# A change to a kernel

A Trainium2 kernel in raw Bass. Each change is traced through the code before it is run; then its result is given, and at the end why.

## The inputs

From the reference program:

~~~python
kernel_name = 'mk_flamingo_gated_d1_seqx_r8_20ba4e'
~~~

The reference program's inputs, by name, type and shape:

~~~text
x: float32 [1, 1024, 128]
ctx_768: float32 [1, 6404, 96]
g_xattn: float32 [1]
g_ffn: float32 [1]
L0_xattn_Wq: float32 [128, 128]
L0_xattn_bq: float32 [128]
L0_xattn_Wk: float32 [96, 128]
L0_xattn_bk: float32 [128]
L0_xattn_Wv: float32 [96, 128]
L0_xattn_bv: float32 [128]
L0_ffn_W1: float32 [8, 128, 512]
L0_ffn_b1: float32 [8, 512]
L0_ffn_W2: float32 [8, 512, 128]
L0_ffn_b2: float32 [8, 128]
L0_ffn_Wr: float32 [128, 8]
L0_ffn_br: float32 [8]
~~~

## The kernel

This version passes the check below. Parts that the changes do not touch are left out, as marked.

~~~python
import itertools
from contextlib import ExitStack
import concourse.bass as bass
from concourse import mybir
F32 = mybir.dt.float32
F32R = mybir.dt.float32r
I32 = mybir.dt.int32
U32 = mybir.dt.uint32
ALU = mybir.AluOpType
ACT = mybir.ActivationFunctionType
AX = mybir.AxisListType
P = 128
BANK = 512
BLOCK_TILES = [2, 3, 3]
NB = len(BLOCK_TILES)
FIRST_TILE = [sum(BLOCK_TILES[:b]) for b in range(NB)]
NATURAL_GROUP = 8
WINDOW = 4
# ... lines 19 to 41 left out
POOL_LO_FROM = 14
STAGE_UNITS = 12
SECOND_ROW_UNIT = 11
TURNED_BY_VECTOR = 9
# ... lines 46 to 51 stand in the diff
        skip_runtime_bounds_check_because="the row is a count of experts held to E - 1, times a constant")[1])
def attention_experts(nc, x, ctx, g_xattn, g_ffn, wq, bq, wk, bk, wv, bv, w1, b1, w2, b2, wr, br, out):
    _, NTOK, D = x.shape
    _, NKEY, C = ctx.shape
    HID = wq.shape[1]
    E, _, H = w1.shape
    NT = NTOK // P
    FULL = NKEY // P
    TAIL = NKEY - FULL * P
    NC = FULL + 1
    CA = C + 1
    NG = -(-NC // NATURAL_GROUP)
    NW = -(-NC // WINDOW)
    UNITS = -(-NC // 2)
    HC = H // P
    FU = E * HC
    PLACED = FIRST_TILE[-1]
    PLACED_LAST = NB - 2
    SLOT_TILES = (TOP * PLACED * P + E * (P - 1)) // P
    LOADS = -(-SLOT_TILES // LOAD_GROUP) * LOAD_GROUP
    SPAN_TILES = BLOCK_TILES[-1]
    SPAN = SPAN_TILES * P
    SCALE = float(HID) ** -0.5
    MAXN = max(BLOCK_TILES) * P
    assert D == P and HID == P and H == HC * P and sum(BLOCK_TILES) == NT and TAIL > 0 and C == 96 and SPAN <= BANK
    assert NB == 3 and E * P <= 3 * SPAN
    xv = x.rearrange("a (p t) d -> p (a t) d", t=NT)
    outv = out.rearrange("a (p t) d -> p (a t) d", t=NT)
# ... lines 80 to 84 left out
    def unit_chunks(i):
        return range(2 * i, min(2 * i + 2, NC))
    NMAX = -(-NKEY // BANK)
    assert NMAX == NW and WINDOW * P == BANK and NB == 3
# ... lines 89 to 92 left out
    PASS = [2 * BANK] * (ROUNDS - 1) + [BANK]
# ... lines 94 to 96 left out
    SLOTS = [(r, t, key, min(PASS[r], ROUND_KEYS[r][1] - key), ROUND_AT[r] + w)
             for r in range(ROUNDS) for w, key in enumerate(range(*ROUND_KEYS[r], PASS[r])) for t in range(BLOCK_TILES[ROUND_BLOCK[r]])]
    SLOTS_UNTIL = [sum(PLACES[k] * BLOCK_TILES[ROUND_BLOCK[k]] for k in range(r + 1)) for r in range(ROUNDS)]
    MAX_UNIT = UNITS - 3
    ROW_UNIT = UNITS - 1
    FIRST_BLOCK_PASSES = [0, 1, 1, 0, 1, 1, 1, 1, 1, 1, 1, 0, 1, 1, 1, 2, 2, 2, 2, 2, 2, 2, 2, 1, 0, 0]
    assert len(FIRST_BLOCK_PASSES) == UNITS
# ... lines 104 to 115 left out
    def split_unit(e):
        last_chunk = ((e + 1) * H - 1) // C
        return last_chunk // 2
# ... lines 119 to 124 stand in the diff
        ctx_both = sb("ctx_both", [P, 2, NC * CA], F32R)
        ctx_hi, ctx_lo = ctx_both[:, 0, :], ctx_both[:, 1, 0:NC * C]
        ctxT_hi = sb("ctxT_hi", [P, NC * P], F32R)
        ctxT_lo = sb("ctxT_lo", [P, NC * P], F32R)
        ch = ctx_hi.rearrange("p (j c) -> p j c", c=CA)
        cl = ctx_lo.rearrange("p (j c) -> p j c", c=C)
        w1_hi = ctxT_hi[:, 0:E * H]
        w1_lo = ctxT_lo[:, 0:E * H]
        w2_hi = ctx_hi[:, 0:E * H].rearrange("p (e c d) -> p e c d", e=E, d=D)
        w2_lo = ctx_lo[:, 0:E * H].rearrange("p (e c d) -> p e c d", e=E, d=D)
        w2_both = ctx_both[:, :, 0:E * H]
        w_raw = sb("w_raw", [P, W_RING, 2, H])
        W_SLOTS = W_RING + (NC * C) // (2 * H)
# ... lines 138 to 145 left out
        wq_sb = sb("wq_sb", [P, HID])
        wk_sb = sb("wk_sb", [CA, HID])
        wkqT = sb("wkqT", [HID, CA + P])
# ... lines 149 to 151 left out
        wv_sb = sb("wv_sb", [CA, HID + 1])
# ... lines 153 to 157 left out
        br_sb = sb("br_sb", [P, E])
        gates = sb("gates", [P, 2])
        tanh_g = sb("tanh_g", [P, 2])
# ... lines 161 to 173 stand in the diff
        drop = sb("drop", [CA, P * BLOCK_TILES[0]])
        pmax = sb("pmax", [P, NT, NMAX])
        nmax = sb("nmax", [P, NT])
        ex_hi = sb("ex_hi", [P, P_RING, 2 * MAXN], F32R)
        ex_lo = sb("ex_lo", [P, P_RING, 2 * MAXN], F32R)
# ... lines 179 to 186 stand in the diff
        le = sb("le", [P, NT, E])
        cmp_gt = sb("cmp_gt", [P, 3, E, E])
        cmp_eq = sb("cmp_eq", [P, 3, E, E])
        rank = sb("rank", [P, NT, E])
        esum = sb("esum", [P, NT])
        einv = sb("einv", [P, NT])
        picked = sb("picked", [P, NT, E])
        psumw = sb("psumw", [P, NT])
# ... lines 195 to 216 stand in the diff
        fetched = w_raw[:, :, :, :].rearrange("p r k n -> p (r k n)")[:, 0:PLACED * TOP * P].rearrange(
            "p (t k n) -> p t k n", k=TOP, n=P)
        xs_hi = sb("xs_hi", [P, 2, P], F32R)
# ... lines 220 to 222 left out
        chosen = sb("chosen", [P, TOP, PLACED, E])
        both = sb("both", [P, PLACED, E])
        offset = sb("offset", [P, PLACED + 1, E])
        ahead = sb("ahead", [P, PLACED + 1, PLACED])
        ahead_rows = sb("ahead_rows", [P, PLACED + 1, E, PLACED])
        full = sb("full", [P, PLACED])
        full_i = sb("full_i", [P, PLACED], I32)
        nth = sb("nth", [P, SLOT_TILES])
        nth_i = sb("nth_i", [P, SLOT_TILES], I32)
        filled = sb("filled", [P, E, PLACED])
# ... lines 233 to 237 left out
        picked_place = sb("picked_place", [P, TOP, PLACED, E])
        slot = sb("slot", [P, TOP, PLACED], U32)
        gain_of = sb("gain_of", [P, TOP, PLACED, E])
        gain = sb("gain", [P, TOP, PLACED])
        last_gain = sb("last_gain", [P, SPAN_TILES])
        r_dram = nc.dram_tensor("routing", [E, SPAN], F32).ap()
        x_slots = nc.dram_tensor("x_slots", [SLOT_TILES * P, D], F32).ap()
        y_slots = nc.dram_tensor("y_slots", [SLOT_TILES * P, D], F32).ap()
        ps = stack.enter_context(nc.psum_tensor("ps", [P, 8, BANK], F32))
        UNIT_BANKS = [ps[:, 0:2, :], ps[:, 2:4, :]]
        MPAIR = ps[:, 4:6, :]
        UB = [ps[:, 6, :], ps[:, 7, :]]
# ... lines 250 to 263 left out
        qk_made, q_lo_ready = sem("qk_made"), sem("q_lo_ready")
        ctx_turned, ctxT_hi_ready, ctxT_f_ready, ctxT_lo_ready = sem("ctx_turned"), sem("ctxT_hi_ready"), sem("ctxT_f_ready"), sem("ctxT_lo_ready")
# ... lines 266 to 269 left out
        scores_ready, ex_ready, lo_ready, ex_used = sem("scores_ready"), sem("ex_ready"), sem("lo_ready"), sem("ex_used")
        pool_lo_ready = sem("pool_lo_ready")
# ... lines 272 to 274 left out
        below_ready, tables_ready, slots_zeroed, zeroes_in = sem("below_ready"), sem("tables_ready"), sem("slots_zeroed"), sem("zeroes_in")
        chosen_ready, rows_counted, columns_ready, slots_ready, gain_ready = sem("chosen_ready"), sem("rows_counted"), sem("columns_ready"), sem("slots_ready"), sem("gain_ready")
        bias_1_in, bias_2_in = sem("bias_1_in"), sem("bias_2_in")
        rows_placed = [sem(f"rows_placed{r}") for r in range(PLACES_UNDER_WAY)]
        rows_fetched = [sem(f"rows_fetched{r}") for r in range(FETCHES_UNDER_WAY)]
        xs_in = [sem(f"xs_in{r}") for r in range(X_RING)]
# ... lines 281 to 285 left out
        first_summed, placed_ready = sem("first_summed"), sem("placed_ready")
        h_made, h_ready, h_lo_ready, h_used = sem("h_made"), sem("h_ready"), sem("h_lo_ready"), sem("h_used")
        r_stored, y_scaled, y_added = sem("r_stored"), sem("y_scaled"), sem("y_added")
# ... lines 289 to 294 stand in the diff
            return slice(FIRST_TILE[b], FIRST_TILE[b] + BLOCK_TILES[b])
        def span(b):
            return slice(FIRST_TILE[b] * P, (FIRST_TILE[b] + BLOCK_TILES[b]) * P)
# ... lines 298 to 303 left out
        assert NW == TURNED_BY_VECTOR + 4
        def row_bank(r):
            return UB[1] if r == 1 else MPAIR[:, 0, :]
        def unit_scores(u, js):
            b = u // UNITS
            n = width(b)
            if b == 0:
                return ps[:, u % 2, 0:len(js) * n].rearrange("p (k n) -> p k n", n=n)
            return UNIT_BANKS[(u + 1) % 2][:, 0:len(js), 0:n]
# ... lines 313 to 318 left out
        assert UNITS % 2 == 0 and SLOTS_UNTIL[0] % 2 == 0 and 2 * width(0) == BANK
        POOL_LO = range(POOL_LO_FROM, UNITS)
        def wait_lo(engine, u):
            if u in POOL_LO:
                engine.wait_ge(pool_lo_ready, u - POOL_LO.start + 1)
            else:
                engine.wait_ge(lo_ready, u + 1 - (len(POOL_LO) if u >= UNITS else 0))
        def all_landed(engine, landed):
            for r in range(len(landed)):
                engine.wait_ge(landed[r], 16 * len(range(r, TOP * PLACED, len(landed))))
        def ex_whole(u, js, n):
            return shared[:, E * P + (u % P_RING) * 2 * P * BLOCK_TILES[0]:][:, 0:len(js) * n].rearrange("p (k n) -> p k n", n=n)
# ... lines 331 to 334 left out
        assert max(POST_FIRST.values()) < UNITS and max(POST_PLACED.values()) < UNITS and max(POST_LAST.values()) < SLOT_TILES
        LAST_TILES = slice(FIRST_TILE[-1], NT)
# ... lines 337 to 353 left out
        bounds = list(itertools.accumulate([NB1 * E, NB1 * E * E, NB1 * E, NB1, PLACED, E, PLACED * E, TOP * PLACED, E], initial=0))
# ... lines 355 to 361 left out
        slot_f = CHOICE[:, bounds[7]:bounds[8]].rearrange("p (k t) -> p k t", t=PLACED)
        end_of = CHOICE[:, bounds[8]:bounds[9]]
        assert bounds[9] <= BANK
# ... lines 365 to 370 left out
        HID_AT = [2 * H, 2 * H + SPAN, 2 * H + 2 * SPAN, H]
        assert H_RING == 4 and SPAN <= H and 2 * H + 3 * SPAN <= P_RING * 2 * MAXN
        def hid(buf, u):
            at = HID_AT[u % H_RING]
            return buf[:, :, :].rearrange("p r n -> p (r n)")[:, at:at + SPAN]
        assert NB * UNITS % 2 == 0
        block = stack.enter_context(nc.Block())
        @block.sync
        def _(sync):
            sync.dma_start(tok[:, tiles(0), :], xv[:, tiles(0), :]).then_inc(x_in, 16)
            sync.dma_start(wk_sb[0:C, :], wk).then_inc(small_in, 16)
            sync.dma_start(wk_sb[C:CA, :], bk.rearrange("(a h) -> a h", a=1)).then_inc(small_in, 16)
            for g in range(NG):
                js = group_chunks(g)
                whole = min(js[-1] + 1, FULL)
                sync.dma_start(raw[:, js[0]:whole, :], ctxv[:, js[0]:whole, :]).then_inc(ctx_in[g], 16)
                if g == 0:
                    later = slice(BLOCK_TILES[0], NT)
# ... lines 389 to 391 left out
            sync.dma_start(wv_sb[0:C, 0:HID], wv).then_inc(w_consts_in, 16)
            sync.dma_start(wv_sb[C:CA, 0:HID], bv.rearrange("(a h) -> a h", a=1)).then_inc(w_consts_in, 16)
            sync.dma_start(wr_sb[:, :], wr).then_inc(w_consts_in, 16)
            sync.dma_start(br_sb[:, :], br.rearrange("(a e) -> a e", a=1).partition_broadcast(P)).then_inc(w_consts_in, 16)
            sync.dma_start(gates[:, 0:1], g_xattn.rearrange("(a e) -> a e", a=1).partition_broadcast(P)).then_inc(w_consts_in, 16)
# ... lines 397 to 408 stand in the diff
                if e >= W_SLOTS:
                    sync.wait_ge(w_lo_ready, e - W_SLOTS + 1)
                slot, landed = weights_slot(e), w_in[e % W_SLOTS]
                sync.dma_start(slot[:, 0, :], w1[e]).then_inc(landed, 16)
                sync.dma_start(slot[:, 1, :].rearrange("p (c d) -> p c d", d=D),
                               w2[e].rearrange("(c p) d -> p c d", p=P)).then_inc(landed, 16)
            for pair in range(E // 2):
# ... lines 416 to 422 left out
                for e in range(2 * pair, 2 * pair + 2):
                    row = b1[e:e + 1, :].partition_broadcast(P).rearrange("p a n -> p (a n)")
                    sync.dma_start(bias_1[:, e * H:(e + 1) * H], row).then_inc(bias_1_in, 16)
            def fetch_routing(e):
# ... lines 427 to 430 left out
                row = r_dram[e:e + 1, :].partition_broadcast(P).rearrange("p a n -> p (a n)")
                sync.dma_start(r_b[:, e % 2, :], row).then_inc(r_b_in[e % 2], 16)
            def load_slots(j):
                if j == 0:
# ... lines 435 to 440 stand in the diff
                sync.dma_start(y_slots[j * P:(j + 1) * P, :], ys[:, j % Y_RING, 0, :]).then_inc(ys_stored[j % Y_RING], 16)
            for j in range(SLOT_TILES):
                load_slots(j)
# ... lines 444 to 450 left out
            sync.wait_ge(placed_ready, PLACED)
            sync.dma_start(outv[:, 0:PLACED, :], result[:, 0:PLACED, :]).then_inc(out_done, 16)
# ... lines 453 to 456 left out
        def _(pool):
# ... lines 458 to 472 left out
            def normalize(k):
                which, b = k // NB, k % NB
                pool.wait_ge(rstd_ready, k + 1)
                for t in range(FIRST_TILE[b], FIRST_TILE[b] + BLOCK_TILES[b]):
                    last = nc.gpsimd.tensor_scalar(norm[:, t, :], tok[:, t, :], mv[:, which, t, 0:1],
# ... lines 478 to 481 left out
            last = TURNED_BY_VECTOR * BANK
            step(nc.gpsimd.memset(ctxT_hi[C:CA, last:NKEY].bitcast(F32), 1.0))
            step(nc.gpsimd.memset(ctxT_hi[C:CA, NKEY:NC * P].bitcast(F32), 0.0))
            nc.gpsimd.memset(ch[:, 0:FULL, C].bitcast(F32), 1.0)
            step(nc.gpsimd.memset(ch[:, FULL, C:CA].bitcast(F32), 0.0))
            nc.gpsimd.memset(ch[0:TAIL, FULL, C:CA].bitcast(F32), 1.0).then_inc(ones_ready, 1)
# ... lines 488 to 490 left out
            def split_ctxT(w):
                js = window_chunks(w)
                n = len(js) * P
                keys = slice(js[0] * P, js[0] * P + n)
                pool.wait_ge(ctxT_f_ready, w + 1)
                nc.gpsimd.tensor_tensor(ctxT_lo[0:C, keys], ctxT_f[w % len(ctxT_f)][0:C, 0:n],
                                        ctxT_hi[0:C, keys].bitcast(F32), ALU.subtract).then_inc(ctxT_lo_ready, 1)
            def split_ctx(g):
                js = group_chunks(g)
                hi = ch[:, js[0]:js[-1] + 1, 0:C]
                pool.wait_ge(ctx_in[g], 16 if js[-1] < FULL else 32)
                nc.gpsimd.tensor_copy(hi, raw[:, js[0]:js[-1] + 1, :]).then_inc(ctx_hi_ready, 1)
                pool.wait_ge(ctx_hi_ready, g + 1)
                nc.gpsimd.tensor_tensor(cl[:, js[0]:js[-1] + 1, :], raw[:, js[0]:js[-1] + 1, :],
# ... lines 505 to 518 left out
            for u in POOL_LO:
                js = unit_chunks(u)
# ... lines 521 to 523 left out
                nc.gpsimd.tensor_tensor(ex_pair(ex_lo, u % P_RING, js, n), ex_whole(u, js, n),
                                        ex_pair(ex_hi, u % P_RING, js, n).bitcast(F32), ALU.subtract).then_inc(pool_lo_ready, 1)
            pool.wait_ge(pool_lo_ready, len(POOL_LO))
            pool.wait_ge(row_ready, 2)
            nc.gpsimd.tensor_tensor(drop[C:CA, :], q_second[C:CA, :].bitcast(F32), q_hi[C:CA, span(0)].bitcast(F32),
# ... lines 529 to 531 left out
            step(nc.gpsimd.memset(wv_sb[:, HID:HID + 1], 0.0))
            nc.gpsimd.memset(wv_sb[C:CA, HID:HID + 1], 1.0).then_inc(column_ready, 1)
# ... lines 534 to 542 left out
            nc.gpsimd.affine_select(out=ahead[:, :, :], in_=ahead[:, :, :], compare_op=ALU.is_gt, fill=0.0,
                                    base=0, pattern=[[1, PLACED + 1], [-1, PLACED]], channel_multiplier=0)
            nc.gpsimd.memset(expert_of[:, :], 0.0)
            nc.gpsimd.iota(full_i[:, :], [[P, PLACED]], base=0, channel_multiplier=0)
            step(nc.gpsimd.iota(nth_i[:, :], [[1, SLOT_TILES]], base=0, channel_multiplier=0))
# ... lines 548 to 554 stand in the diff
            def split_weights(e):
                pool.wait_ge(w1_hi_ready, e + 1)
                first = nc.gpsimd.tensor_tensor(w1_lo[:, e * H:(e + 1) * H], weights_slot(e)[:, 0, :],
# ... lines 558 to 566 left out
            def place_rows(t):
                for k in range(TOP):
# ... lines 569 to 571 left out
                    nc.gpsimd.indirect_dma_start(x_slots[:, :], bass.IndirectOffsetOnAxis(ap=slot[:, k, t:t + 1], axis=0),
                                                 norm[:, t, :], None).then_inc(rows_placed[r], 16)
# ... lines 574 to 577 left out
            pool.wait_ge(zeroes_in, 16)
            for t in range(PLACED):
                place_rows(t)
            pool.wait_ge(columns_ready, 1)
            pool.wait_ge(bias_2_in, 16)
            def sum_slots(j):
# ... lines 584 to 589 left out
                nc.gpsimd.tensor_tensor(half, half, bias_2[:, bass.ds(at, P)], ALU.add).then_inc(ys_summed, 1)
# ... lines 591 to 618 left out
        def _(act):
# ... lines 620 to 628 left out
            def copy_ctxT_hi(w):
                js = window_chunks(w)
# ... lines 631 to 635 left out
                nc.scalar.copy(ctxT_hi[0:rows_, js[0] * P:js[0] * P + n],
                               window_bank(w)[0:rows_, 0:n]).then_inc(ctxT_hi_ready, 1)
            def copy_ctxT_whole(w):
                n = len(window_chunks(w)) * P
                nc.scalar.copy(ctxT_f[w][0:C, 0:n], window_bank(w)[0:C, 0:n]).then_inc(ctxT_f_ready, 1)
            def copy_x(b):
                act.wait_ge(x_turned, b + 1)
                nc.scalar.copy(xT[:, span(b)], x_home(b)[:, 0:width(b)]).then_inc(x_copied, 1)
# ... lines 644 to 665 left out
            def beside_first_block(i):
# ... lines 667 to 672 left out
                if i == 3:
                    nc.scalar.copy(q_second[0:C, :], q_hi[0:C, span(0)].bitcast(F32)).then_inc(q_second_ready, 1)
# ... lines 675 to 678 left out
            def post(b, i):
                n = width(b)
                if step_at(b, i, "u_copy"):
                    act.wait_ge(ex_used, (b + 1) * UNITS)
                    n_u = n if b else 2 * n
                    nc.scalar.copy(u_sb[:, 0:n_u], UB[b % 2][0:CA, 0:n_u]).then_inc(u_copied, 1)
                if step_at(b, i, "first_copy"):
                    act.wait_ge(first_projected, 1)
                    nc.scalar.activation(first_share, UB[0][:, N0 * (HID + 1):N0 * (HID + 2)], ACT.Exp)
                    nc.scalar.copy(first_proj, UB[0][:, 0:N0 * (HID + 1)].rearrange("p (t h) -> p t h", h=HID + 1)).then_inc(first_copied, 1)
# ... lines 689 to 693 left out
                if step_at(b, i, "normalize_last"):
                    nc.scalar.activation(norm[:, NT - 1, :], tok[:, NT - 1, :], ACT.Identity, bias=lean[:, NT - 1:NT],
                                         scale=rstd[:, 1, NT - 1:NT]).then_inc(norm_ready, 1)
                if step_at(b, i, "turn"):
# ... lines 698 to 700 left out
                    nc.scalar.copy(xT[:, span(b)], UB[b % 2][:, 0:n]).then_inc(x_copied, 1)
# ... lines 702 to 709 left out
            def round_first(e):
                act.wait_ge(scores_ready, (NB - 1) * UNITS + ((e + 1) * HC - 1) // 2 + 1)
                act.wait_ge(w_in[e % W_SLOTS], 32 * (e // W_SLOTS + 1))
                nc.scalar.copy(w1_hi[:, e * H:(e + 1) * H], weights_slot(e)[:, 0, :]).then_inc(w1_hi_ready, 1)
            def round_second(e):
                act.wait_ge(ex_used, (NB - 1) * UNITS + split_unit(e) + 1)
                nc.scalar.copy(w2_hi[:, e, :, :].rearrange("p c d -> p (c d)"), weights_slot(e)[:, 1, :]).then_inc(w2_hi_ready, 1)
            def round_slots(j):
                act.wait_ge(xs_turned, j + 1)
                if j >= 2:
                    act.wait_ge(hs_made, j - 1)
                nc.scalar.copy(xs_hi[:, j % 2, :], xs_bank(j)).then_inc(xs_hi_ready, 1)
            for b in range(NB):
                n = width(b)
                for i in range(UNITS):
                    u = b * UNITS + i
                    js = unit_chunks(i)
                    act.wait_ge(scores_ready, u + 1)
# ... lines 728 to 730 left out
                    scores = unit_scores(u, js)
                    nc.scalar.activation(ex_pair(ex_hi, u % P_RING, js, n), scores, ACT.Exp)
                    if u == POOL_LO.start:
                        act.wait_ge(ctxT_lo_ready, TURNED_BY_VECTOR)
                    whole = ex_whole(u, js, n) if u in POOL_LO else scores
# ... lines 736 to 740 left out
                    if b == NB - 1:
# ... lines 742 to 746 left out
                        for j, unit in enumerate(FIRST_SLOTS):
                            if i == unit:
                                round_slots(j)
            def rectify_slots(j):
                act.wait_ge(hs_turned, j + 1)
                if j < 2:
                    act.wait_ge(ex_used, NB * UNITS - 2 + j)
# ... lines 754 to 761 left out
            def rectify(u):
# ... lines 763 to 766 left out
                elif u == H_RING - 1:
                    act.wait_ge(ys_made, SLOT_TILES - 1)
                src = bank_of_hidden(u)[:, 0:SPAN]
# ... lines 770 to 779 stand in the diff
            rectify_slots(SLOT_TILES - 1)
            rectify(0)
            copy_slots(SLOT_TILES - 2)
# ... lines 783 to 788 left out
            for columns_ in (slice(0, P), slice(P, SPAN)):
# ... lines 790 to 794 left out
        def _(dve):
# ... lines 796 to 809 left out
            def split_q(b):
                dve.wait_ge(q_hi_ready, b + 1)
                nc.vector.scalar_tensor_tensor(out=q_lo[:, span(b)], in0=UB[1][0:C, 0:width(b)],
                                               scalar=bias_col[0:C, :],
                                               in1=q_hi[0:C, span(b)].bitcast(F32), op0=ALU.add,
                                               op1=ALU.subtract).then_inc(q_lo_ready, 1)
# ... lines 816 to 825 left out
            def row_max(r):
                b = ROUND_BLOCK[r]
                dve.wait_ge(max_row, r + 1)
                row = q_second[C:CA, :] if r == 1 else q_hi[C:CA, span(b)]
                ins = nc.vector.tensor_tensor(row, row_bank(r)[C:CA, 0:width(b)], q_hi[C:CA, span(b)].bitcast(F32), ALU.add)
                ins.then_inc(row_ready, 1)
            def split_window(w):
                js = window_chunks(w)
                keys = slice(js[0] * P, js[0] * P + len(js) * P)
                dve.wait_ge(ctxT_hi_ready, w + 1)
# ... lines 836 to 839 left out
            nc.vector.memset(flat(UNIT_BANKS[1])[C:CA, :], 1.0).then_inc(psum_ones, 1)
# ... lines 841 to 994 left out
            def split_slots(j):
                dve.wait_ge(xs_hi_ready, j + 1)
                nc.vector.tensor_tensor(xs_lo[:, j % 2, :], xs_bank(j), xs_hi[:, j % 2, :].bitcast(F32),
                                        ALU.subtract).then_inc(xs_lo_ready, 1)
            for b in range(NB):
                n = width(b)
                for i in range(UNITS):
                    u = b * UNITS + i
                    js = unit_chunks(i)
# ... lines 1004 to 1011 left out
                    if u not in POOL_LO:
# ... lines 1013 to 1015 left out
                        whole = unit_scores(u, js)
                        nc.vector.tensor_tensor(ex_pair(ex_lo, u % P_RING, js, n), whole,
                                                ex_pair(ex_hi, u % P_RING, js, n).bitcast(F32),
# ... lines 1019 to 1027 left out
                    if b == 0 and i == 0:
                        split_window(NW - 1)
# ... lines 1030 to 1038 left out
                    if b == NB - 1:
                        for j, unit in enumerate(FIRST_SLOTS):
                            if i == unit:
                                split_slots(j)
# ... lines 1043 to 1045 left out
            for v in range(SLOT_TILES + 1):
                if v < SLOT_TILES:
# ... lines 1048 to 1054 left out
                    if v >= 2:
                        dve.wait_ge(hs_turned, v - 1)
                    nc.vector.tensor_tensor(h_sum[:, v % 2, :], hs_bank(v)[:, 0:H],
                                            bias_1[:, bass.ds(columns[v // LOAD_GROUP % 2][v % LOAD_GROUP], H)],
# ... lines 1059 to 1072 stand in the diff
                dve.wait_ge(h_used, (e + 1) * HC)
                dve.wait_ge(r_b_in[e % 2], 16 * (e // 2 + 1))
                if e == 0:
# ... lines 1076 to 1078 left out
                dst = y_r[:, e % 2, :] if e else acc
                nc.vector.scalar_tensor_tensor(out=dst, in0=y_bank(e)[:, 0:SPAN],
# ... lines 1081 to 1094 left out
            for u in range(FU):
# ... lines 1096 to 1099 left out
                nc.vector.tensor_tensor(hid(ex_lo, u), bank_of_hidden(u)[:, 0:SPAN], hid(ex_hi, u).bitcast(F32),
# ... lines 1101 to 1103 left out
                for n, unit in enumerate(GATHER_UNITS):
# ... lines 1105 to 1107 left out
            for piece, base in enumerate((tok, result)):
                dve.wait_ge(sum_turned, piece + 1)
                src = UB[1 - piece][:, 0:SPAN].rearrange("p (t d) -> p t d", d=P)
# ... lines 1111 to 1120 left out
        def _(pe):
# ... lines 1122 to 1134 left out
            def turn_window(w):
                js = window_chunks(w)
                pe.wait_ge(ctx_in[js[0] // NATURAL_GROUP], 16 if js[-1] < FULL else 32)
                if 4 <= w < TURNED_BY_VECTOR:
                    pe.wait_ge(ctxT_f_ready, w - 3)
                elif w >= TURNED_BY_VECTOR + 2:
                    pe.wait_ge(max_reduced, SLOTS_UNTIL[0] - (NW - 1 - w))
# ... lines 1142 to 1154 left out
            def make_qk(b):
                dst = UB[1][0:CA, 0:width(b)]
                pe.wait_ge(fold_copied, 1)
                pe.wait_ge(x_copied, b + 1)
                nc.tensor.matmul(dst, mq_sb[:, :], xT[:, span(b)], start=True, stop=True).then_inc(qk_made, 1)
            def score_for_max(s):
# ... lines 1161 to 1165 left out
                elif s == 1:
                    pe.wait_ge(q_lo_ready, 1)
# ... lines 1168 to 1171 left out
                pe.wait_ge(ctxT_hi_ready, (key + w - 1) // BANK + 1)
# ... lines 1173 to 1180 left out
            def turn_max(r):
# ... lines 1182 to 1184 left out
                if r == 1:
                    pe.wait_ge(q_lo_ready, NB)
# ... lines 1187 to 1206 left out
            for w in range(TURNED_BY_VECTOR, NW - 2):
                turn_window(w)
            turn_max(0)
            for w in range(NW - 2, NW):
                turn_window(w)
            def beside_first_block(i):
                for b, unit in TURN_X_UNIT.items():
                    if i == unit:
                        pe.wait_ge(q_lo_ready, b)
# ... lines 1216 to 1225 left out
            def scores(b, i):
                u = b * UNITS + i
                n = width(b)
                if i == 0 or u == STAGE_UNITS:
                    pe.wait_ge(row_ready, round_of(b, i) + 1)
                    pe.wait_ge(q_lo_ready, b + 1)
                if b == 0:
                    window = unit_chunks(i)[-1] // WINDOW
# ... lines 1234 to 1237 left out
                q = q_second[:, :] if round_of(b, i) == 1 else q_hi[:, span(b)]
                if u < 2:
                    pe.wait_ge(ctxT_f_ready, TURNED_BY_VECTOR)
                    pe.wait_ge(x_copied, 2)
                if u >= 2 and u != UNITS:
                    if u - 2 in POOL_LO:
# ... lines 1244 to 1249 stand in the diff
                    nc.tensor.matmul(dst, ctxT_hi[0:CA, keys], q, start=True, stop=False)
# ... lines 1251 to 1256 stand in the diff
                js = unit_chunks(i)
                stage = round_of(b, i) == 1
                dst = UB[b % 2][:, n:2 * n] if stage else UB[b % 2][:, 0:n]
                first, final = {0: (0, 2 * STAGE_UNITS - 1), 1: (2 * STAGE_UNITS, NC - 1)}.get(round_of(b, i), (0, NC - 1))
                wait_lo(pe, u)
                if u == 0:
                    pe.wait_ge(ctxT_lo_split, NW - TURNED_BY_VECTOR)
                if b == 0:
                    g = js[-1] // NATURAL_GROUP
# ... lines 1266 to 1271 left out
                for k, j in enumerate(js):
                    hi = ex_hi[:, u % P_RING, k * n:(k + 1) * n]
                    lo = ex_lo[:, u % P_RING, k * n:(k + 1) * n]
                    nc.tensor.matmul(dst[0:CA, :], ch[:, j, :], hi, start=(j == first), stop=False)
                    nc.tensor.matmul(dst[0:C, :], cl[:, j, :], hi, start=False, stop=False)
                    last = nc.tensor.matmul(dst[0:CA, :], ch[:, j, :], lo, start=False, stop=(j == final))
                last.then_inc(ex_used, 1)
            def post(b, i):
                n, nt = width(b), BLOCK_TILES[b]
                bank = UB[b % 2]
                if step_at(b, i, "project"):
                    pe.wait_ge(u_copied, b + 1)
                    pe.wait_ge(column_ready, 1)
                    for t in range(nt):
                        last = nc.tensor.matmul(bank[:, t * (HID + 1):(t + 1) * (HID + 1)], u_sb[:, t * P:(t + 1) * P],
                                                wv_sb[:, :], start=True, stop=True)
                    if b == 0:
                        pe.wait_ge(drop_ready, 1)
                        for t in range(nt):
                            at = nt * (HID + 1) + t
                            last = nc.tensor.matmul(bank[:, at:at + 1], drop[C:CA, t * P:(t + 1) * P], ctxT_hi[C:CA, 0:1].bitcast(F32),
                                                    start=True, stop=True)
                    last.then_inc(projected if b else first_projected, 1)
                if step_at(b, i, "project_second"):
                    pe.wait_ge(first_copied, 1)
                    for t in range(nt):
                        last = nc.tensor.matmul(bank[:, t * (HID + 1):(t + 1) * (HID + 1)], u_sb[:, n + t * P:n + (t + 1) * P],
# ... lines 1299 to 1302 left out
                if step_at(b, i, "logits"):
                    pe.wait_ge(x_copied, NB + b + 1)
                    for t in range(nt):
                        ft = FIRST_TILE[b] + t
                        last = nc.tensor.matmul(bank[:, t * E:(t + 1) * E], xT[:, ft * P:(ft + 1) * P], wr_sb[:, :],
# ... lines 1308 to 1315 left out
                if step_at(b, i, "count"):
# ... lines 1317 to 1320 left out
                    nc.tensor.matmul(bank[:, 0:PLACED * E], below[:, :], rows_of, start=True, stop=True)
                    nc.tensor.matmul(bank[:, PLACED * E:2 * PLACED * E], ones[:, :], rows_of, start=True,
                                     stop=True).then_inc(rows_counted, 1)
            def turn_slots(j):
                pe.wait_ge(xs_in[j % X_RING], 16 * (j // X_RING + 1))
                if j >= 2:
                    pe.wait_ge(xs_lo_ready, j)
                else:
                    pe.wait_ge(slots_ready, 1)
                nc.tensor.transpose(xs_bank(j), XS[j % X_RING], ident[:, :]).then_inc(xs_turned, 1)
# ... lines 1331 to 1333 left out
            def slot_hidden(j):
                at = columns[j // LOAD_GROUP % 2][j % LOAD_GROUP]
                pe.wait_ge(xs_lo_ready, j + 1)
                if j == 0:
                    pe.wait_ge(w_lo_ready, POOL_SPLITS_1)
                    pe.wait_ge(w1_lo_split, E - POOL_SPLITS_1)
                    wait_lo(pe, NB * UNITS - 2)
                if j >= 2:
                    pe.wait_ge(hs_summed, j - 1)
                dst = hs_bank(j)[:, 0:H]
                nc.tensor.matmul(dst, xs_hi[:, j % 2, :], w1_hi[:, bass.ds(at, H)], start=True, stop=False)
                nc.tensor.matmul(dst, xs_hi[:, j % 2, :], w1_lo[:, bass.ds(at, H)], start=False, stop=False)
                nc.tensor.matmul(dst, xs_lo[:, j % 2, :], w1_hi[:, bass.ds(at, H)], start=False, stop=True).then_inc(hs_made, 1)
            def turn_slot_hidden(j):
                pe.wait_ge(hs_summed, j + 1)
                if j < 2:
                    wait_lo(pe, NB * UNITS - 1)
# ... lines 1351 to 1355 left out
            def slot_output(j):
# ... lines 1357 to 1362 left out
                dst = ys_bank(j).rearrange("p (k d) -> p k d", k=2)
                for c in range(HC):
                    hi, lo = hsT(ex_hi, j)[:, c * P:(c + 1) * P], hsT(ex_lo, j)[:, c * P:(c + 1) * P]
                    from_c = w2_both[:, :, c * P:]
                    nc.tensor.matmul(dst, hi, from_c[:, :, bass.ds(at, P)], start=(c == 0), stop=False)
                    last = nc.tensor.matmul(dst[:, 0, :], lo, from_c[:, 0, bass.ds(at, P)], start=False, stop=(c == HC - 1))
                last.then_inc(ys_made, 1)
# ... lines 1370 to 1379 stand in the diff
                if u == 0:
                    pe.wait_ge(xT_lo_ready, 1)
                if u < 2:
# ... lines 1383 to 1387 left out
                dst = bank_of_hidden(u)[:, 0:SPAN]
                rows_ = slice(u * P, (u + 1) * P)
                nc.tensor.matmul(dst, w1_hi[:, rows_], xT_hi[:, :], start=True, stop=False)
                nc.tensor.matmul(dst, w1_hi[:, rows_], xT_lo[:, :], start=False, stop=False)
                nc.tensor.matmul(dst, w1_lo[:, rows_], xT_hi[:, :], start=False, stop=True).then_inc(h_made, 1)
            for v in range(NB * UNITS + LAG):
                b, i = divmod(v, UNITS)
# ... lines 1395 to 1409 left out
                if v >= LAG:
                    values(*divmod(v - LAG, UNITS))
# ... lines 1412 to 1416 left out
                if b == NB - 1 and i in FIRST_SLOTS:
                    turn_slots(FIRST_SLOTS.index(i))
            def expert_out(u):
# ... lines 1420 to 1426 left out
                dst = y_bank(e)[:, 0:SPAN]
                hi, lo = hid(ex_hi, u), hid(ex_lo, u)
                nc.tensor.matmul(dst, w2_hi[:, e, c, :], hi, start=(c == 0), stop=False)
                nc.tensor.matmul(dst, w2_hi[:, e, c, :], lo, start=False, stop=False)
                nc.tensor.matmul(dst, w2_lo[:, e, c, :], hi, start=False, stop=(c == HC - 1)).then_inc(h_used, 1)
# ... lines 1432 to 1476 left out
    for i, (shape, dtype) in enumerate(_OUTS):
# ... lines 1478 to 1483 left out
~~~

## The check

Each version is built for the chip and then run in the instruction-level simulator with its race detector on. The run must end, and the outputs must be finite and agree with the reference within bounds. A version can fail by a data race, a semaphore race, a deadlock, NaN or inf, wrong values, a read of memory that it has not written, or a refusal by the build. The simulator fills memory that was never written with NaN and refuses most reads of bytes that still belong to an earlier tile.

## Change 1, to the kernel above

~~~diff
--- before.py
+++ after.py
@@ -46,6 +46,8 @@
 GATHER_UNITS = [12, 13, 14, 16, 18, 20, 22, 24, 26, 28]
 PLACES_UNDER_WAY, FETCHES_UNDER_WAY = 2, 2
 FETCHES_AHEAD = 8
+HALF = P // 2
+PAIRED_FROM = 6
 def load_columns(nc, engine, row, last):
     return list(nc.values_load_multi_w_load_instructions(
         row, engines=[engine], min_val=0, max_val=last,
@@ -119,6 +121,10 @@
     with ExitStack() as stack:
         def sb(name, shape, dt=F32):
             return stack.enter_context(nc.sbuf_tensor(name, shape, dt))
+        def sb_shared(name, shape):
+            with nc.sbuf_tensor(name, shape, F32) as plain:
+                pass
+            return plain, sb(name + "_r", shape, F32R)
         def sem(name):
             return stack.enter_context(nc.semaphore(name))
         raw = sb("raw", [P, NC, C])
@@ -161,13 +167,13 @@
         minus_half = sb("minus_half", [P, NT])
         earlier = sb("earlier", [P, E, E])
         tok = sb("tok", [P, NT, D])
-        norm = sb("norm", [P, NT, D])
+        norm, norm_r = sb_shared("norm", [P, NT, D])
         stats = sb("stats", [P, 2, NT, 6])
         mv = sb("mv", [P, 2, NT, 2])
         veps = sb("veps", [P, 2, NT])
         rstd = sb("rstd", [P, 2, NT])
         lean = sb("lean", [P, NT])
-        xT = sb("xT", [P, NTOK])
+        xT, xT_r = sb_shared("xT", [P, NTOK])
         q_hi = sb("q_hi", [CA, NTOK], F32R)
         q_lo = sb("q_lo", [C, NTOK], F32R)
         q_second = sb("q_second", [CA, P * BLOCK_TILES[0]], F32R)
@@ -179,8 +185,8 @@
         u_sb = sb("u_sb", [CA, BANK])
         rsum = sb("rsum", [P, NT])
         gsum = sb("gsum", [P, NT])
-        xT_hi = sb("xT_hi", [P, SPAN], F32R)
-        xT_lo = sb("xT_lo", [P, SPAN], F32R)
+        before_hi, xT_hi = sb_shared("xT_hi", [P, SPAN])
+        before_lo, xT_lo = sb_shared("xT_lo", [P, SPAN])
         lg = sb("lg", [P, NT, E])
         lmax = sb("lmax", [P, NT])
         ld = sb("ld", [P, NT, E])
@@ -195,22 +201,30 @@
         pinv = sb("pinv", [P, NT])
         routed = sb("routed", [P, NT, E])
         rT = sb("rT", [E, SPAN])
-        shared = sb("shared", [P, 6 * BANK])
+        shared, shared_r = sb_shared("shared", [P, 6 * BANK])
         acc = shared[:, 0:SPAN]
         y_r = shared[:, SPAN:3 * SPAN].rearrange("p (k n) -> p k n", k=2)
         r_b = shared[:, 3 * SPAN:5 * SPAN].rearrange("p (k n) -> p k n", k=2)
         bias_2 = shared[:, 0:E * P]
         N0 = BLOCK_TILES[0]
-        first_proj = shared[:, E * P:E * P + N0 * (HID + 1)].rearrange("p (t h) -> p t h", h=HID + 1)
-        first_share = shared[:, E * P + N0 * (HID + 1):E * P + N0 * (HID + 2)]
+        first_proj = before_lo[:, 0:N0 * (HID + 1)].rearrange("p (t h) -> p t h", h=HID + 1)
+        first_share = before_lo[:, N0 * (HID + 1):N0 * (HID + 2)]
+        PAIRS = 6 * BANK // P
+        odd_keys = shared_r[HALF:P, :]
         X_SPARE, Y_RING = 3, 3
         x_spare = shared[:, 5 * SPAN:5 * SPAN + X_SPARE * P].rearrange("p (r n) -> p r n", n=P)
         ys = shared[:, 5 * SPAN + X_SPARE * P:5 * SPAN + (X_SPARE + 2 * Y_RING) * P].rearrange("p (r k n) -> p r k n", k=2, n=P)
         assert 5 * SPAN + (X_SPARE + 2 * Y_RING) * P <= 6 * BANK
-        XS = ([x_spare[:, r, :] for r in range(X_SPARE)] + [norm[:, t, :] for t in range(PLACED)]
-              + [xT[:, t * P:(t + 1) * P] for t in range(PLACED)])
+        XS = ([norm[:, t, :] for t in range(PLACED)] + [xT[:, t * P:(t + 1) * P] for t in range(PLACED)]
+              + [x_spare[:, r, :] for r in range(X_SPARE)])
         X_RING = len(XS)
         result = norm
+        CREST = P - C
+        norm_flat = norm_r[:, :, :].rearrange("p t d -> p (t d)")
+        def q_mixed(b):
+            return (xT_r if b == 1 else norm_flat)[:, span(b)]
+        def q_odd(b):
+            return (norm_flat if b == 1 else xT_r)[HALF:P, span(b)]
         ctxT_f = [w_raw[:, r, k, :] for r in range(W_RING) for k in range(2)] + [shared[:, k * BANK:(k + 1) * BANK] for k in range(6)]
         assert H == BANK and SPAN <= BANK
         h_sum = w_raw[:, 0, :, :]
@@ -289,6 +303,7 @@
         r_b_in = [sem("r_b_in0"), sem("r_b_in1")]
         sum_turned, y_turned, result_ready = sem("sum_turned"), sem("y_turned"), sem("result_ready")
         dve_step = sem("dve_step")
+        keys_moved, pairs_moved, q_moved = sem("keys_moved"), sem("pairs_moved"), sem("q_moved")
         def width(b):
             return BLOCK_TILES[b] * P
         def tiles(b):
@@ -397,12 +412,20 @@
             sync.dma_start(gates[:, 1:2], g_ffn.rearrange("(a e) -> a e", a=1).partition_broadcast(P)).then_inc(w_consts_in, 16)
             sync.dma_start(rows[0:E * HC, :], b1.rearrange("e (c p) -> (e c) p", p=P)).then_inc(w_consts_in, 16)
             sync.dma_start(rows[E * HC:NROW, :], b2).then_inc(w_consts_in, 16)
+            sync.wait_ge(ctxT_hi_ready, NW)
+            sync.dma_start(ctxT_lo[C:P, :].bitcast(F32), ctxT_hi[HALF:C, :].bitcast(F32)).then_inc(keys_moved, 16)
+            for b in range(1, NB):
+                sync.wait_ge(q_lo_ready, b + 1)
+                sync.dma_start(q_mixed(b)[0:C, :].bitcast(F32), q_hi[0:C, span(b)].bitcast(F32)).then_inc(q_moved, 16)
+                sync.dma_start(q_mixed(b)[C:P, :].bitcast(F32), q_lo[HALF:C, span(b)].bitcast(F32)).then_inc(q_moved, 16)
+                sync.dma_start(q_odd(b).bitcast(F32), q_lo[0:HALF, span(b)].bitcast(F32)).then_inc(q_moved, 16)
             sync.wait_ge(ctxT_lo_ready, TURNED_BY_VECTOR)
-            sync.dma_start(bias_2[:, :], b2.rearrange("(a e) d -> a (e d)", a=1).partition_broadcast(P).rearrange(
-                "p a n -> p (a n)")).then_inc(bias_2_in, 16)
+            sync.wait_ge(pool_lo_ready, len(POOL_LO))
+            sync.dma_start(odd_keys.bitcast(F32).rearrange("p (i k) -> p i k", k=P), ctxT_hi[0:HALF, 0:2 * PAIRS * P].bitcast(F32).rearrange(
+                "p (i two k) -> p i two k", two=2, k=P)[:, :, 1, :]).then_inc(pairs_moved, 16)
             sync.wait_ge(slots_zeroed, 1)
             sync.dma_start(x_slots.rearrange("(j p) d -> p j d", p=P),
-                           x_spare[:, 0, :].unsqueeze(1).to_broadcast([P, SLOT_TILES, P])).then_inc(zeroes_in, 16)
+                           before_hi[:, 0:P].unsqueeze(1).to_broadcast([P, SLOT_TILES, P])).then_inc(zeroes_in, 16)
             for e in range(E):
                 if e == W_RING:
                     sync.wait_ge(ctx_lo_ready, NG)
@@ -435,6 +458,10 @@
                     all_landed(sync, rows_placed)
                 if j >= X_RING:
                     sync.wait_ge(xs_turned, j - X_RING + 1)
+                if j == X_RING - X_SPARE:
+                    sync.wait_ge(scores_ready, NB * UNITS)
+                    sync.dma_start(bias_2[:, :], b2.rearrange("(a e) d -> a (e d)", a=1).partition_broadcast(P).rearrange(
+                        "p a n -> p (a n)")).then_inc(bias_2_in, 16)
                 sync.dma_start(XS[j % X_RING], x_slots[j * P:(j + 1) * P, :]).then_inc(xs_in[j % X_RING], 16)
             def store_slots(j):
                 sync.wait_ge(ys_summed, j + 1)
@@ -548,7 +575,7 @@
             nc.gpsimd.tensor_copy(full[:, :], full_i[:, :])
             nc.gpsimd.tensor_copy(nth[:, :], nth_i[:, :]).then_inc(tables_ready, 1)
             pool.wait_ge(ctxT_lo_ready, TURNED_BY_VECTOR)
-            nc.gpsimd.memset(x_spare[:, 0, :], 0.0).then_inc(slots_zeroed, 1)
+            nc.gpsimd.memset(before_hi[:, 0:P], 0.0).then_inc(slots_zeroed, 1)
             inverse_deviation(NB)
             normalize(NB)
             inverse_deviation(NB + 1)
@@ -770,10 +797,10 @@
                 nc.scalar.activation(hid(ex_hi, u), src, ACT.Relu, bias=cols[:, u:u + 1])
                 nc.scalar.activation(src, src, ACT.Relu, bias=cols[:, u:u + 1]).then_inc(h_ready, 1)
             for v in range(SLOT_TILES):
+                if v + 2 < SLOT_TILES:
+                    round_slots(v + 2)
                 if v >= 1:
                     rectify_slots(v - 1)
-                if v + 2 < SLOT_TILES:
-                    round_slots(v + 2)
                 if v >= 2:
                     copy_slots(v - 2)
                 post(NB - 1, v)
@@ -1059,14 +1086,14 @@
                                             ALU.add).then_inc(hs_summed, 1)
                     if (v + 1) % LOAD_GROUP == 0 and v + 1 < SLOT_TILES:
                         slot_columns(v + 1)
+                if v + 2 < SLOT_TILES:
+                    split_slots(v + 2)
                 if v >= 1:
                     j = v - 1
                     dve.wait_ge(hs_hi_ready, j + 1)
                     nc.vector.scalar_tensor_tensor(out=hsT(ex_lo, j), in0=hsT_bank(j)[:, 0:H], scalar=0.0,
                                                    in1=hsT(ex_hi, j).bitcast(F32), op0=ALU.max,
                                                    op1=ALU.subtract).then_inc(hs_lo_ready, 1)
-                if v + 2 < SLOT_TILES:
-                    split_slots(v + 2)
                 if v < SLOT_TILES:
                     post(NB - 1, v)
             def scale_output(e):
@@ -1244,6 +1271,9 @@
                         pe.wait_ge(ex_ready, u - 1)
                     else:
                         wait_lo(pe, u - 2)
+                if b:
+                    scores_later(b, i).then_inc(scores_ready, 1)
+                    return
                 for k, j in enumerate(unit_chunks(i)):
                     dst = unit_scores(u, unit_chunks(i))[:, k, :]
                     keys = slice(j * P, (j + 1) * P)
@@ -1251,6 +1281,24 @@
                     nc.tensor.matmul(dst, ctxT_hi[0:C, keys], q_lo[:, span(b)], start=False, stop=False)
                     last = nc.tensor.matmul(dst, ctxT_lo[0:C, keys], q_hi[0:C, span(b)], start=False, stop=True)
                 last.then_inc(scores_ready, 1)
+            def scores_later(b, i):
+                js = unit_chunks(i)
+                dst = unit_scores(b * UNITS + i, js)
+                if i == 0:
+                    pe.wait_ge(keys_moved, 16)
+                    pe.wait_ge(q_moved, 3 * 16 * b)
+                for k, j in enumerate(js):
+                    nc.tensor.matmul(dst[:, k, :], ctxT_hi[0:CA, j * P:(j + 1) * P], q_hi[:, span(b)], start=True, stop=False)
+                for k, j in enumerate(js):
+                    nc.tensor.matmul(dst[:, k, :], ctxT_lo[:, j * P:(j + 1) * P], q_mixed(b), start=False, stop=False)
+                for k, j in enumerate(js):
+                    if k and j // 2 < PAIRS and (b > 1 or i >= PAIRED_FROM):
+                        pe.wait_ge(pairs_moved, 16)
+                        last = nc.tensor.matmul(dst[:, k, :], odd_keys[:, j // 2 * P:(j // 2 + 1) * P], q_odd(b), start=False, stop=True)
+                    else:
+                        last = nc.tensor.matmul(dst[:, k, :], ctxT_hi[0:HALF, j * P:(j + 1) * P], q_lo[0:HALF, span(b)],
+                                                start=False, stop=True)
+                return last
             def values(b, i):
                 u = b * UNITS + i
                 n = width(b)
@@ -1370,10 +1418,10 @@
             def slot_tile(v):
                 if v < SLOT_TILES:
                     slot_hidden(v)
+                if v + 2 < SLOT_TILES:
+                    turn_slots(v + 2)
                 if 1 <= v <= SLOT_TILES:
                     turn_slot_hidden(v - 1)
-                if v + 2 < SLOT_TILES:
-                    turn_slots(v + 2)
                 if (v + 1) % LOAD_GROUP == 0 and v + 1 < SLOT_TILES:
                     slot_columns(v + 1)
             def hidden(u):
~~~

### Trace

1. Hunks in order.
 - Constants `HALF` = 64 and `PAIRED_FROM` = 6.
 - `sb_shared` gives F32 and F32R names for `norm`, `xT`, `xT_hi`, `xT_lo` and `shared`.
 - `first_proj` and `first_share` move to `before_lo`. `odd_keys` covers `shared_r[64:128]`. `XS` is reordered. `q_mixed` and `q_odd` lie on `xT`/`norm`.
 - New semaphores are `keys_moved`, `pairs_moved`, `q_moved`.
 - Sync gains DMAs for keys, q and odd keys. The zero source becomes `before_hi`. The `bias_2` load moves to slot 10.
 - Pool's memset target moves. ACT, DVE and PE reorder their slot stages.
 - `scores_later` replaces the three products for b = 1, 2.

2. Sizes. `BLOCK_TILES` sums to 8 and `FIRST_TILE` = 0, 2, 5. `FIRST_BLOCK_PASSES` holds 26 entries, so UNITS = 26 and NC is 51 or 52. PLACED = 5, SPAN = 384, `PAIRS` = 24. The pairs DMA reads columns 0:6144, within at least 51*128 = 6528. `first_share` ends at 2*130 = 260, inside 384.

3. `sb_shared` opens and closes the plain tensor, then opens the `_r` tensor of equal bytes. Both take the same next stack place if the allocation is a stack. Each pair replaces one tensor, so SBUF does not grow.

4. Are the products right? The first is k_hi·q_hi over 97 rows. The second uses `ctxT_lo[:, ...]`: rows 0:96 hold k_lo against q_hi, and rows 96:128 hold k_hi[64:96] against q_lo[64:96]. The third is k_hi[0:64]·q_lo[0:64]. Together these are the old three products, so no value changes beyond rounding. For odd chunks, `odd_keys` and `q_odd` both start at partition 64, carrying the same 64 rows. The two chunks write `dst[:, 0, :]` and `dst[:, 1, :]`, different banks, so the two 64-row products of one unit, from different row tiles, do not share a bank.

5. Is every byte of the new operands written? `q_mixed(b)` receives rows 0:96 and 96:128, `q_odd(b)` rows 64:128, and `ctxT_lo[C:P, :]` all columns. `sync.wait_ge(ctxT_hi_ready, NW)` precedes the key DMA. Bytes are covered.

6. Does anything still own those bytes? For b = 1, `xT` columns 256:640 were last read by `make_qk(1)`, which precedes `q_lo_ready` 2. `norm` of those tiles was turned before that. For b = 2 the roles swap, after `q_lo_ready` 3. Later rewrites of norm and xT for a block need that block's finished attention, hence its scores. XS uses tiles 0..4 only, so it misses block 2's operands.

7. Does `shared` collide? `ctxT_f` is read by pool up to `ctxT_lo_ready` 9, and `ex_whole` by pool for u = 14..25. Sync waits on `ctxT_lo_ready` and `pool_lo_ready` 12 before `odd_keys`. `bias_2` overwrites columns 0:1024 only after `sync.wait_ge(scores_ready, NB * UNITS)`, and x_spare slots 10..12 load after that. Ordered.

8. Is `q_moved` counted safely? Sync runs, for b = 1: wait `q_lo_ready` 2, then three DMAs each with `.then_inc(q_moved, 16)`. For b = 2: wait `q_lo_ready` 3, then three more on the same semaphore. PE at (1, 0) runs `pe.wait_ge(q_moved, 3 * 16 * b)` = 48; at (2, 0) it waits for 96.

9. Could something hold b = 2's DMAs back until PE has passed 48, or until b = 1's have landed? The only gate is `q_lo_ready` 3. `turn_max(1)` has `pe.wait_ge(q_lo_ready, NB)`, and its row feeds `row_ready` 2, which PE needs at u = 12. So `q_lo_ready` 3 is reached during block 0, before PE comes to scores of u = 26. Sync never waits on `q_moved` itself. All six DMAs may therefore be in flight when PE's wait for 48 stands.

10. What can meet 48? The Trainium skill, on DMA semaphores, says each increment of 16 is up to 16 single steps from engines finishing independently, and that two in-flight DMAs sharing one semaphore let the later one's steps fill the count of the earlier. Here b = 2's steps can supply part of 48 while one of b = 1's copies is still missing.

11. Does another wait before `scores_later(1, 0)` close this? `keys_moved` is incremented by an earlier, separate DMA, and DMA completion is not FIFO per issuing engine. `row_ready`, `q_lo_ready` and `ex_ready` concern compute results. In block 1 `pairs_moved` is waited for only from i = 6, after the wait for 48. Nothing closes it. The surrounding code gives each in-flight slot its own semaphore (`xs_in`, `rows_placed`, `r_b_in`, `w_in`), while `q_moved` does not.

12. Reordered slot stages: at v = 0 PE does `slot_hidden(0)` then `turn_slots(2)`, which needs `xs_lo_ready` 2, made in block 2. ACT `round_slots(2)` needs `xs_turned` 3 and `hs_made` 1. DVE's `split_slots(2)` then feeds `turn_slots(3)` at v = 1. The wheel turns. Bank sharing of `xs_bank` with `hsT_bank` stands in left-out lines.

13. Does the late `bias_2` block? Pool waits `bias_2_in` after placing rows. Block 2's scores must finish first; `turn_slots` for the first slots needs loads 0, 1, issued before slot 10. Whether pool's `split_weights` calls come after that wait, and so could hold back `w_lo_ready` for the weight loads, is in left-out lines. Nothing printed shows a cycle.

14. Zero source: pool memsets `before_hi`, `slots_zeroed` gates the DMA, and `zeroes_in` gates the scatters. `xT_hi` is rewritten only after slots have been loaded, which follows the scatters.

15. Weighing: the arithmetic and the aliasing hold on the printed lines. The fault is the intermediate wait at 48 on `q_moved`, fed by six DMAs with no ordering between the two groups. It exists in the program's structure on every schedule, and the wait is met before any data consequence. The forecast is a semaphore race. The remaining doubt is whether the detector reports it when all six copies landed long before PE arrives.

Verdict before the run: it fails with a semaphore race (chance of passing: 17 in 100).

### Result

The version failed with a semaphore race.

~~~text
SemaphoreRace: PE (I-3257) waits for semaphore $237 q_moved >= 48, which can be met by SP (I-76) (incremented it to 16), SP (I-77) (incremented it to 32), SP (I-78) (incremented it to 48) and also by SP (I-80) (incremented it to 64), SP (I-81) (incremented it to 80), SP (I-82) (incremented it to 96): on hardware the wait may pass after either.
~~~

## Trying a fix

Steps 8 to 10 found it: SP's I-76 to I-78 are block 1's copies, I-80 to I-82 block 2's, and either group can help meet PE's 48 on `q_moved`. Sync must hold block 2's group until 48, which needs no further semaphore.

~~~diff
--- before.py
+++ after.py
@@ -417,4 +417,6 @@
             for b in range(1, NB):
                 sync.wait_ge(q_lo_ready, b + 1)
+                if b > 1:
+                    sync.wait_ge(q_moved, 3 * 16 * (b - 1))
                 sync.dma_start(q_mixed(b)[0:C, :].bitcast(F32), q_hi[0:C, span(b)].bitcast(F32)).then_inc(q_moved, 16)
                 sync.dma_start(q_mixed(b)[C:P, :].bitcast(F32), q_lo[HALF:C, span(b)].bitcast(F32)).then_inc(q_moved, 16)
~~~

Block 2's increments now come after all 48 that PE counts, so they cannot stand in for a missing copy; 96 is the full total. The new wait depends only on three copies already issued, so it adds no cycle. The remaining risk is a second fault hidden by the first, such as the late `bias_2` load against left-out stores in the slot loop, or reused bytes under `shared`, `norm` and `xT`. Chance of passing: 72 in 100.

The patched version passed the check.

The pass bears out the cause and shows no second fault within the check; the patched version was not run on a chip. The patch cures the fault. It gives up the overlap of the two blocks' copies and holds the later DMAs on sync's queue behind block 1's. "Sync must hold block 2's group" is too strong: a semaphore for each block would also do. The forecast's `bias_2` risk was a guess at left-out stores.

## Why change 1 failed

The deciding rule is in the Trainium skill on DMA semaphores: a count below the total of the DMAs in flight that share it does not show which of them landed. An increment that a wait did not count is safe when it is ordered after the wait, or after the increments that the wait counted. Block 2's increments were ordered after neither. Before the change there were no such copies: PE read `q_hi` and `q_lo` directly, behind `q_lo_ready`.

A chip could be harmed: PE could read `q_mixed(1)` or `q_odd(1)` before a b = 1 copy has landed. Such a stale read is not run, and may be rare, since the copies are issued well before block 1.

The trace in hindsight. The forecast before the run was right, by the real cause. Steps 8 to 10 decided it, and they hold.

Step 12's bank sharing, step 13's order of pool's weight splits and step 14's claim on the rewrite of `xT_hi` rested partly on left-out lines. The result settles step 15's doubt: the detector does object to a wait that a later group could help meet, even where the counted copies may have landed early. The patched version keeps the aliasing, the late `bias_2` load and the stage reordering, so within the check those doubts close too.

To carry over. When a change adds groups of DMAs that count on one semaphore, check each wait for a value below the final total: unless the next group is already ordered after that wait, or after the earlier group has landed, make one of these orders hold, for instance by a wait on the issuing engine for the earlier group's full count, or give each group a semaphore of its own.
